# A change to a kernel

A Trainium2 kernel in Tile for eight cores. Each change is traced through the code before it is run; then its result is given, and at the end why.

## The inputs

From the reference program:

~~~python
kernel_name = 'mk_xattn_seq_d1_seqx_r2_7e8176'
_drawn_inputs = setup_float32
def setup_float32(seed: int=0):
    np.random.seed(seed)
    _w = jnp.asarray
    def _rec_inputs():
        import jax
        import jax.numpy as jnp
        _rk = jax.random.key(0)
        x = -0.000125 + 0.9999 * jax.random.normal(jax.random.fold_in(_rk, 1), (16, 100, 512), jnp.float32)
        _lenS = 100 - jax.random.randint(jax.random.fold_in(_rk, 7), (16,), 0, max(1, 100 // 4) + 1, jnp.int32)
        _lenS2 = 722 - jax.random.randint(jax.random.fold_in(_rk, 8), (16,), 0, max(1, 722 // 4) + 1, jnp.int32)
        _ctx_512P = jax.random.normal(jax.random.fold_in(_rk, 11), (16, 16, 256), jnp.float32)
        _ctx_512c = jax.random.dirichlet(jax.random.fold_in(_rk, 511), 0.3 * jnp.ones((16,), jnp.float32), (16, 722))
        _ctx_512t = jnp.einsum('bsk,bkd->bsd', _ctx_512c, _ctx_512P)
        _ctx_512t = _ctx_512t * jax.lax.rsqrt(jnp.mean(jnp.square(_ctx_512t)) + 1e-12) * 0.953939
        ctx_512 = 0.000227908 + 0.99994 * (_ctx_512t + 0.3 * jax.random.normal(jax.random.fold_in(_rk, 611), (16, 722, 256), jnp.float32))
        return (x, ctx_512)
    x, ctx_512 = _rec_inputs()
    def _L0_xattn_setup():
        import jax, jax.numpy as jnp
        import numpy as np
        B, T, E = (8, 2048, 512)
        M, L = (128, 256)
        EPS = 1e-06
        key = jax.random.key(0)
        ks = jax.random.split(key, 5)
        return {'emb': jax.random.normal(ks[0], (B, T, E), dtype=jnp.float32), 'latent': jax.random.normal(ks[1], (B, M, L), dtype=jnp.float32), 'Wq': jax.random.normal(ks[2], (E, E), dtype=jnp.float32) * (1.0 / np.sqrt(E)), 'bq': jnp.zeros((E,), dtype=jnp.float32), 'Wk': jax.random.normal(ks[3], (L, E), dtype=jnp.float32) * (1.0 / np.sqrt(L)), 'bk': jnp.zeros((E,), dtype=jnp.float32), 'Wv': jax.random.normal(ks[4], (L, E), dtype=jnp.float32) * (1.0 / np.sqrt(L)), 'bv': jnp.zeros((E,), dtype=jnp.float32), 'gamma': jnp.ones((E,), dtype=jnp.float32), 'beta': jnp.zeros((E,), dtype=jnp.float32)}
    _L0_xattn_all = _L0_xattn_setup()
    _L0_xattn_in = {k: v for k, v in _L0_xattn_all.items() if k in ('Wq', 'bq', 'Wk', 'bk', 'Wv', 'bv', 'gamma', 'beta')}
    del _L0_xattn_all
    return {'x': x, 'ctx_512': ctx_512, 'L0_xattn_Wq': _L0_xattn_in['Wq'], 'L0_xattn_bq': _L0_xattn_in['bq'], 'L0_xattn_Wk': _L0_xattn_in['Wk'], 'L0_xattn_bk': _L0_xattn_in['bk'], 'L0_xattn_Wv': _L0_xattn_in['Wv'], 'L0_xattn_bv': _L0_xattn_in['bv'], 'L0_xattn_gamma': _L0_xattn_in['gamma'], 'L0_xattn_beta': _L0_xattn_in['beta']}
def setup_float32(seed=0):
    import zlib
    import numpy as np
    out = dict(_drawn_inputs(seed))
    spreads = {'L0_xattn_bq': (0.0, 0.1),
     'L0_xattn_bk': (0.0, 0.1),
     'L0_xattn_bv': (0.0, 0.1),
     'L0_xattn_gamma': (1.0, 0.2),
     'L0_xattn_beta': (0.0, 0.1)}
    factors = {}
    for name, (base, spread) in spreads.items():
        noise = np.random.default_rng([zlib.crc32(name.encode()), seed]).standard_normal(out[name].shape)
        drawn = base * np.exp(spread * noise) if base else spread * noise
        out[name] = jnp.asarray(drawn.astype(out[name].dtype))
    for name, factor in factors.items():
        out[name] = (out[name] * factor).astype(out[name].dtype)
    return out
def setup_inputs():
    return {k: jnp.asarray(v).astype(jnp.bfloat16) for k, v in setup_float32(0).items()}
~~~

## The kernel

This version passes the check below.

~~~python
import math
from contextlib import ExitStack
import concourse.tile as tile
from concourse import bass, mybir
from concourse.libnrt import PhysicalAddress, logical_to_physical_core_id
from concourse.replica_groups import get_dma_mask_from_physical
FP32 = mybir.dt.float32
BF16 = mybir.dt.bfloat16
AF = mybir.ActivationFunctionType
ALU = mybir.AluOpType
AX = mybir.AxisListType
ET = mybir.EngineType
T, E, L, M, NB = 100, 512, 256, 722, 2
NJ = 6
P = 121
FULL = 120
SCALE = 1.0 / math.sqrt(E)
EPS = 1e-6
def input_shard_spec():
    return {
        "x": (("core_a", "core_b", "hbm"), None, None),
        "ctx_512": (("core_a", "core_b", "hbm"), None, None),
    }
def _phys_of(logical):
    return PhysicalAddress.from_phys(logical_to_physical_core_id(logical))
def kernel(tc: tile.TileContext, ins: dict, outs: list) -> None:
    nc = tc.nc
    with ExitStack() as st:
        _body(nc, tc, ins, outs, st)
def _body(nc, tc, ins, outs, st):
    x, ctx = ins["x"], ins["ctx_512"]
    wq, wk, wv = ins["L0_xattn_Wq"], ins["L0_xattn_Wk"], ins["L0_xattn_Wv"]
    bq, bk, bv = ins["L0_xattn_bq"], ins["L0_xattn_bk"], ins["L0_xattn_bv"]
    gamma, beta = ins["L0_xattn_gamma"], ins["L0_xattn_beta"]
    out = outs[0]
    PS = bass.MemoryType.PSUM
    H = E // 2
    sb = st.enter_context(tc.tile_pool(name="sb", bufs=1))
    ps_t = st.enter_context(tc.tile_pool(name="ps_t", bufs=2, space=PS))
    ps_a = st.enter_context(tc.tile_pool(name="ps_a", bufs=2, space=PS))
    ps_b = st.enter_context(tc.tile_pool(name="ps_b", bufs=2, space=PS))
    ps_y = st.enter_context(tc.tile_pool(name="ps_y", bufs=2, space=PS))
    x_n = sb.tile([T, NB, E], BF16, name="x_n")
    wq_n = [sb.tile([128, 4, 256], BF16, name=f"wq_n{h}") for h in range(2)]
    wk_n = sb.tile([128, 2, E], BF16, name="wk_n")
    wv_n = sb.tile([128, 3, E], BF16, name="wv_n")
    ctx_n = [sb.tile([128, NJ, L], BF16, name=f"ctx_n{b}") for b in range(NB)]
    bq_c = sb.tile([128, 2, 2], BF16, name="bq_c")
    bk_c = sb.tile([128, 2, 2], BF16, name="bk_c")
    gam = sb.tile([T, E], BF16, name="gam")
    bet = sb.tile([T, E], BF16, name="bet")
    ident = sb.tile([128, 128], BF16, name="ident")
    ones = sb.tile([128, 128], BF16, name="ones")
    inv128 = sb.tile([128, 128], BF16, name="inv128")
    junk = sb.tile([128, E], BF16, name="junk")
    gath = [sb.tile([T, 8, E], BF16, name=f"gath{b}") for b in range(NB)]
    coll = st.enter_context(tc.collective(replica_groups=[list(range(8))], shared_outs=[g[:, 1:8, :] for g in gath], sems=8))
    with tc.manual_schedule():
        nc.scalar.preload_act_table_set("natural_log_exp_and_others")
        nc.scalar.dma_start(out=bq_c[:], in_=bq[:].rearrange("(h p i) -> p h i", h=2, i=2))
        nc.scalar.dma_start(out=bk_c[:], in_=bk[:].rearrange("(h p i) -> p h i", h=2, i=2))
        nc.sync.dma_start(out=x_n[:], in_=x.rearrange("b t e -> t b e"))
        nc.vector.memset(ones[:], 1.0)
        nc.vector.memset(wv_n[:, 2, :], 0.0)
        nc.gpsimd.dma_start(out=wv_n[0:1, 2, :], in_=bv[:].rearrange("(o f) -> o f", o=1))
        nc.gpsimd.memset(ident[:], 0.0)
        nc.gpsimd.affine_select(out=ident[:], in_=ident[:], compare_op=ALU.not_equal, fill=1.0,
                                base=0, pattern=[[-1, 128]], channel_multiplier=1)
        nc.vector.memset(inv128[:], 1.0 / 128)
        for b in range(NB):
            nc.vector.memset(ctx_n[b][96:128, 2:NJ, :], 0.0)
        def load_wq(h):
            nc.sync.dma_start(out=wq_n[h][:], in_=wq[:, 256 * h:256 * (h + 1)].rearrange("(k p) f -> p k f", p=128))
        load_wq(0)
        nc.sync.dma_start(out=wk_n[:], in_=wk.rearrange("(c p) f -> p c f", p=128))
        load_wq(1)
        def load_ctx(b, lo, hi):
            nc.sync.dma_start(out=ctx_n[b][0:FULL, lo:hi, :],
                              in_=ctx[b, 0:FULL * NJ, :].rearrange("(p j) l -> p j l", j=NJ)[:, lo:hi, :])
        def load_ctx_rest(b, eng):
            eng.dma_start(out=ctx_n[b][FULL:P, 0:2, :],
                          in_=ctx[b, FULL * NJ:M, :].rearrange("(p j) l -> p j l", p=1))
        load_ctx(0, 0, 3)
        nc.sync.dma_start(out=wv_n[:, 0:2, :], in_=wv.rearrange("(c p) f -> p c f", p=128))
        load_ctx(0, 3, NJ)
        load_ctx_rest(0, nc.gpsimd)
        load_ctx_rest(1, nc.gpsimd)
        load_ctx(1, 0, NJ)
        nc.sync.dma_start(out=gam[:], in_=gamma[:].partition_broadcast(T))
        nc.sync.dma_start(out=bet[:], in_=beta[:].partition_broadcast(T))
        wu = ps_y.tile([128, 512], FP32, name="y")
        def warm(n, dst):
            for i in range(n):
                nc.tensor.matmul(dst[:].rearrange("p (a b) -> p a b", b=128), ones[:],
                                 ones[:].unsqueeze(1).to_broadcast([128, 4, 128]), start=True, stop=True)
        warm(5, wu)
        xT = sb.tile([128, 4, NB, T], BF16, name="xT")
        nms = sb.tile([T, NB], FP32, name="nms")
        x_c = sb.tile([T, NB, E], BF16, name="x_c")
        for b in range(NB):
            pt = ps_t.tile([128, 4, T], BF16, name="pt")
            for k in range(4):
                nc.tensor.transpose(pt[:, k, :], x_n[:, b, k * 128:(k + 1) * 128], ident[:T, :T])
            nc.vector.tensor_copy(xT[:, :, b, :], pt[:])
            nc.scalar.activation(junk[:T], x_n[:, b, :], AF.Copy, scale=-1.0 / E, accum_out=nms[:, b:b + 1])
        for b in range(NB):
            nc.vector.tensor_scalar(x_c[:, b, :], x_n[:, b, :], nms[:, b:b + 1], None, ALU.add)
        qT = sb.tile([128, 4, NB * T], BF16, name="qT")
        pms = {}
        def q_mm(c):
            h, i = divmod(c, 2)
            pool = ps_a if h == 0 else ps_b
            pms[c] = pool.tile([128, NB * T], FP32, name="pa" if h == 0 else "pb")
            for bs in ([slice(0, 1), slice(1, 2)] if h == 0 else [slice(0, 2)]):
                for k in range(4):
                    nc.tensor.matmul(pms[c][:, bs.start * T:bs.stop * T], wq_n[h][:, k, i::2], xT[:, k, bs, :],
                                     start=(k == 0), stop=(k == 3))
            if i == 0:
                nc.vector.tensor_scalar(qT[:, c, :], pms[c][:], bq_c[:, h, i:i + 1], None, ALU.add)
            else:
                nc.scalar.activation(qT[:, c, :], pms[c][:], AF.Identity, bias=bq_c[:, h, i:i + 1])
        cT = [sb.tile([128, 2, NJ, P], BF16, name=f"cT{b}") for b in range(NB)]
        w = [sb.tile([P, NJ, T], BF16, name=f"w{b}") for b in range(NB)]
        wn = [sb.tile([P, NJ, T], BF16, name=f"wn{b}") for b in range(NB)]
        nmx = [sb.tile([P, NJ], FP32, name=f"nmx{b}") for b in range(NB)]
        sm = [sb.tile([P, NJ], FP32, name=f"sm{b}") for b in range(NB)]
        rs = [sb.tile([P, NJ], FP32, name=f"rs{b}") for b in range(NB)]
        wcT = [sb.tile([128, 3, T], BF16, name=f"wcT{b}") for b in range(NB)]
        ss = [sb.tile([T, 2], FP32, name=f"ss{b}") for b in range(NB)]
        sse = [sb.tile([T, 1], FP32, name=f"sse{b}") for b in range(NB)]
        lnv = [sb.tile([T, 1], FP32, name=f"lnv{b}") for b in range(NB)]
        rstd = [sb.tile([T, 1], FP32, name=f"rstd{b}") for b in range(NB)]
        yg = [sb.tile([T, E], BF16, name=f"yg{b}") for b in range(NB)]
        ys, pws, scs = {}, {}, {}
        def ctx_T(b, h, mid=None):
            pt = ps_t.tile([128, 2, 3, 122], BF16, name="pt")
            hs = slice(3 * h, 3 * h + 3)
            for l in range(2):
                for i in range(3):
                    nc.tensor.transpose(pt[:, l, i, :P], ctx_n[b][:P, 3 * h + i, l * 128:(l + 1) * 128], ident[:P, :P])
            if mid is None:
                nc.vector.tensor_copy(cT[b][:, :, hs, :], pt[:, :, :, :P])
            else:
                nc.vector.tensor_copy(cT[b][:, 0, hs, :], pt[:, 0, :, :P])
                mid()
                nc.vector.tensor_copy(cT[b][:, 1, hs, :], pt[:, 1, :, :P])
        def scores(b, h):
            alt = (b, h) == (1, 0)
            sc = (ps_y if alt else ps_b).tile([P, 3, T], FP32, name="y" if alt else "pb")
            scs[b, h] = sc
            tsl = slice(b * T, (b + 1) * T)
            for l in range(2):
                for i in range(3):
                    nc.tensor.matmul(sc[:, i, :], cT[b][:, l, 3 * h + i, :], qpT[:, l, tsl],
                                     start=(i == 0 and l == 0), stop=False)
            nc.tensor.matmul(sc[:], inv128[:, :P], cb[:, tsl].unsqueeze(1).to_broadcast([128, 3, T]),
                             start=False, stop=True)
        def smax(b, lo, hi):
            h, i = divmod(lo, 3)
            nc.vector.tensor_reduce(nmx[b][:, lo:hi], scs[b, h][:, i:i + hi - lo, :], AX.X, ALU.max, negate=True)
        def sexp(b, h):
            for i in range(3):
                j = 3 * h + i
                nc.scalar.activation(w[b][:, j, :], scs[b, h][:, i, :], AF.Exp, bias=nmx[b][:, j:j + 1],
                                     accum_out=sm[b][:, j:j + 1])
        def recip(b, lo, hi):
            nc.vector.reciprocal(rs[b][:, lo:hi], sm[b][:, lo:hi])
        def snorm(b, lo, hi, eng):
            if hi - lo == 1 and eng is nc.vector:
                eng.tensor_scalar(wn[b][:, lo, :], w[b][:, lo, :], rs[b][:, lo:hi], None, ALU.mult)
            else:
                eng.tensor_tensor(wn[b][:, lo:hi, :], w[b][:, lo:hi, :],
                                  rs[b][:, lo:hi].unsqueeze(2).to_broadcast([P, hi - lo, T]), ALU.mult)
        def wctx(b, lo, hi):
            if lo == 0:
                pws[b, 0] = ps_a.tile([128, T], FP32, name="pa")
                pws[b, 1] = ps_a.tile([128, 2, T], FP32, name="pa")
            for j in range(lo, hi):
                k = P if j < 2 else FULL
                for l in (1, 2, 0):
                    lhs = ctx_n[b][:k, j, l * 128:(l + 1) * 128] if l < 2 else ones[:k, :128]
                    dst = pws[b, 0][:] if l == 0 else pws[b, 1][:, l - 1, :]
                    nc.tensor.matmul(dst, lhs, wn[b][:k, j, :], start=(j == 0 and l < 2), stop=(j == NJ - 1 and l != 1))
        def y_alloc(b):
            for e in range(2):
                ys[b, e] = (ps_t if b == 0 else ps_y).tile([128, E], FP32, name="pt" if b == 0 else "y")
        def y_res(b):
            for e in range(2):
                nc.tensor.matmul(ys[b, e][:T, :H], ident[:T, :T], x_c[:, b, e * H:(e + 1) * H], start=True, stop=False)
        def evict_w(b):
            nc.vector.tensor_copy(wcT[b][:, 1:3, :], pws[b, 1][:])
            if b == 0:
                nc.vector.tensor_copy(wcT[b][:, 0, :], pws[b, 0][:])
            else:
                nc.scalar.copy(wcT[b][:, 0, :], pws[b, 0][:])
        def y_val(b):
            for e in range(2):
                es = slice(e * H, (e + 1) * H)
                for l in (1, 2, 0):
                    nc.tensor.matmul(ys[b, e][:T, :H], wcT[b][:, l, :], wv_c[:, l, es], start=False, stop=(l == 0))
        def sq(b, e):
            nc.scalar.activation(junk[:T, :H], ys[b, e][:T, :H], AF.Square, scale=1.0 / math.sqrt(E),
                                 accum_out=ss[b][:, e:e + 1])
        def ygm(b, e):
            nc.vector.tensor_tensor(yg[b][:, e * H:(e + 1) * H], ys[b, e][:T, :H], gam[:, e * H:(e + 1) * H], ALU.mult)
        def sse_(b):
            nc.vector.tensor_scalar(sse[b][:], ss[b][:, 0:1], EPS, None, ALU.add)
        def rstd_(b):
            nc.scalar.activation(lnv[b][:], ss[b][:, 1:2], AF.Ln, bias=sse[b][:])
            nc.scalar.activation(rstd[b][:], lnv[b][:], AF.Exp, scale=-0.5)
        def ln_out(b):
            for e in range(2):
                es = slice(e * H, (e + 1) * H)
                nc.vector.scalar_tensor_tensor(gath[b][:, 0, es], yg[b][:, es], rstd[b][:], bet[:, es], ALU.mult, ALU.add)
        qpT = sb.tile([128, 2, NB * T], BF16, name="qpT")
        cb = sb.tile([128, NB * T], BF16, name="cb")
        wvs = sb.tile([128, 3], FP32, name="wvs")
        wv_c = sb.tile([128, 3, E], BF16, name="wv_c")
        def rowsum_v(c):
            nc.vector.tensor_scalar(wv_c[:, c, :], wv_n[:, c, :], -1.0 / E, None, ALU.mult, ALU.add,
                                    accum_out=wvs[:, c:c + 1])
        q_mm(0)
        q_mm(1)
        rowsum_v(2)
        wkT = sb.tile([128, 4, 2, 128], BF16, name="wkT")
        for h in range(2):
            pt = ps_t.tile([128, 2, 2, 128], BF16, name="pt")
            for i in range(2):
                for l in range(2):
                    nc.tensor.transpose(pt[:, i, l, :], wk_n[:, l, 256 * h + i:256 * (h + 1):2], ident[:])
            if h == 0:
                nc.vector.tensor_copy(wkT[:, 0:2, :, :], pt[:])
            else:
                nc.scalar.copy(wkT[:, 2:4, :, :], pt[:])
        q_mm(2)
        q_mm(3)
        pq = [ps_a.tile([128, NB * T], FP32, name="pa") for l in range(2)]
        def qp_mm(c):
            for l in range(2):
                nc.tensor.matmul(pq[l][:], wkT[:, c, l, :], qT[:, c, :], start=(c == 0), stop=(c == 3))
        pc = ps_y.tile([128, NB * T], FP32, name="y")
        def pc_mm(c):
            h, i = divmod(c, 2)
            nc.tensor.matmul(pc[:], bk_c[:, h, i:i + 1].to_broadcast([128, 128]), qT[:, c, :],
                             start=(c == 0), stop=(c == 3))
        rowsum_v(1)
        ctx_T(0, 0)
        qp_mm(0)
        qp_mm(1)
        qp_mm(2)
        qp_mm(3)
        for c in range(4):
            pc_mm(c)
        nc.scalar.mul(qpT[:, 0, :], pq[0][:], SCALE)
        nc.vector.tensor_scalar(qpT[:, 1, :], pq[1][:], SCALE, None, ALU.mult)
        nc.scalar.mul(cb[:], pc[:], SCALE)
        rowsum_v(0)
        for c in (2, 1, 0):
            nc.gpsimd.tensor_tensor(wv_c[:, c, :], wv_n[:, c, :], wvs[:, c:c + 1].to_broadcast([128, E]), ALU.add)
        for l in range(2):
            pt = ps_t.tile([128, 3, 122], BF16, name="pt")
            for i in range(3):
                nc.tensor.transpose(pt[:, i, :P], ctx_n[0][:P, 3 + i, l * 128:(l + 1) * 128], ident[:P, :P])
            if l == 0:
                nc.vector.tensor_copy(cT[0][:, l, 3:6, :], pt[:, :, :P])
            else:
                nc.scalar.copy(cT[0][:, l, 3:6, :], pt[:, :, :P])
        scores(0, 0)
        smax(0, 0, 3)
        sexp(0, 0)
        ctx_T(1, 0)
        scores(0, 1)
        smax(0, 3, 6)
        sexp(0, 1)
        ctx_T(1, 1, lambda: recip(0, 0, 3))
        snorm(0, 0, 3, nc.gpsimd)
        scores(1, 0)
        smax(1, 0, 3)
        sexp(1, 0)
        recip(0, 3, 5)
        scores(1, 1)
        wctx(0, 0, 3)
        snorm(0, 3, 5, nc.vector)
        recip(0, 5, 6)
        wctx(0, 3, 5)
        smax(1, 3, 6)
        sexp(1, 1)
        snorm(0, 5, 6, nc.vector)
        wctx(0, 5, 6)
        y_alloc(0)
        y_alloc(1)
        y_res(0)
        y_res(1)
        recip(1, 0, 3)
        snorm(1, 0, 3, nc.gpsimd)
        evict_w(0)
        y_val(0)
        recip(1, 3, 5)
        wctx(1, 0, 3)
        snorm(1, 3, 5, nc.vector)
        recip(1, 5, 6)
        wctx(1, 3, 5)
        snorm(1, 5, 6, nc.vector)
        wctx(1, 5, 6)
        sq(0, 0)
        sq(0, 1)
        ygm(0, 0)
        sse_(0)
        ygm(0, 1)
        rstd_(0)
        evict_w(1)
        ln_out(0)
        y_val(1)
        sq(1, 0)
        ygm(1, 0)
        sse_(1)
        sq(1, 1)
        rstd_(1)
        ygm(1, 1)
        ln_out(1)
    out_v = out[:, :, :].rearrange("(r b) t e -> b t r e", b=NB)
    pieces = [(0, slice(0, H)), (0, slice(H, E)), (1, slice(0, H)), (1, slice(H, E))]
    for arm in tc.SwitchCoreId([ET.Pool, ET.SP], n=128):
        rank = arm.logical % 8
        pa = [_phys_of(arm.logical - rank + r) for r in range(8)]
        if rank == 0:
            coll.wait_entry_barrier(synchronizes=[])
            n = [bin(get_dma_mask_from_physical(p.phys, arm.pa.phys)).count("1") for p in pa]
            for i, (b, es) in enumerate(pieces):
                if i % 2 == 0:
                    nc.sync.dma_start(out=out_v[b, :, 0, :], in_=gath[b][:, 0, :])
                for g in range(2):
                    lo, hi = (1, 4) if g == 0 else (4, 8)
                    coll.wait_inc(coll.sems[2 * i + g], sum(n[lo:hi]), acquire=[gath[b][:, lo:hi, es]])
                    nc.sync.dma_start(out=out_v[b, :, lo:hi, es], in_=gath[b][:, lo:hi, es])
        else:
            g = 0 if rank < 4 else 1
            for i, (b, es) in enumerate(pieces):
                coll.remote_dma(gath[b][:, rank, es], gath[b][:, 0, es], remote_sem=coll.sems[2 * i + g],
                                pid=pa[0].pnc, routing_id=pa[0].rid,
                                dma_engine_mask=get_dma_mask_from_physical(arm.pa.phys, pa[0].phys))
~~~

## The check

Each version is built for the chip and then run in the instruction-level simulator with its race detector on. The run must end, and the outputs must be finite and agree with the reference within bounds. A version can fail by a data race, a semaphore race, a deadlock, NaN or inf, wrong values, a read of memory that it has not written, or a refusal by the build. The simulator fills memory that was never written with NaN and refuses most reads of bytes that still belong to an earlier tile. Tile gives a tile its slot at its first write; tiles of one tag take their slots in the order in which the code first writes them, while other ready work may be reordered; a deadlock over slots is found when the kernel is built.

## Change 1, to the kernel above

~~~diff
--- before.py
+++ after.py
@@ -206,8 +206,7 @@
         def sse_(b):
             nc.vector.tensor_scalar(sse[b][:], ss[b][:, 0:1], EPS, None, ALU.add)
         def rstd_(b):
-            nc.scalar.activation(lnv[b][:], ss[b][:, 1:2], AF.Ln, bias=sse[b][:])
-            nc.scalar.activation(rstd[b][:], lnv[b][:], AF.Exp, scale=-0.5)
+            nc.gpsimd.tensor_scalar(rstd[b][:], ss[b][:, 1:2], sse[b][:], -0.5, ALU.add, ALU.pow)
         def ln_out(b):
             for e in range(2):
                 es = slice(e * H, (e + 1) * H)
@@ -283,9 +282,9 @@
         snorm(0, 3, 5, nc.vector)
         recip(0, 5, 6)
         wctx(0, 3, 5)
+        snorm(0, 5, 6, nc.vector)
         smax(1, 3, 6)
         sexp(1, 1)
-        snorm(0, 5, 6, nc.vector)
         wctx(0, 5, 6)
         y_alloc(0)
         y_alloc(1)
~~~

### Trace

1. The diff, hunk by hunk.
 - Hunk 1, `rstd_`: two ScalarE activations (Ln into `lnv[b]`, Exp into `rstd[b]`) become one `nc.gpsimd.tensor_scalar` with add then pow. It touches `ss[b][:, 1:2]`, `sse[b]` and `rstd[b]`, all SBUF FP32 `[100, 1]`. `lnv[b]` loses its only writer and reader.
 - Hunk 2: `snorm(0, 5, 6, nc.vector)` moves ahead of `smax(1, 3, 6)` and `sexp(1, 1)`. It touches `wn[0]`, `w[0]`, `rs[0]` and the VectorE order. No pool tag, PSUM tile or semaphore of `coll` changes.

2. Values of the new `rstd_`. Formerly ln(ss1 + sse), then exp(-0.5·that), which is (ss1 + sse)^-0.5. Now `ALU.add` with `sse[b]`, then `ALU.pow` with -0.5 gives the same expression. `sse_` sets sse = ss0 + 1e-6. Each `sq` uses scale 1/sqrt(512), so ss0 + ss1 is the mean square over 512 columns. The base is at least 1e-6 and is normally of order one, so pow meets no negative or zero base. The value agrees.

3. Operand legality on GpSimd. Could any operand lie in PSUM, which GpSimd cannot reach? `ss`, `sse` and `rstd` all come from `sb.tile`, so all are SBUF. The input is `[100, 1]` FP32, the pointer scalar `sse[b][:]` is `[100, 1]` FP32, the second scalar an immediate, and the output FP32 `[100, 1]`. All start at partition 0. Mixed pointer and immediate scalars already appear on VectorE in `scalar_tensor_tensor` style; whether Pool evaluates `pow` is not stated by the Trainium skill. The printed lines contain no refusal of it, so this remains the residual risk of the build.

4. Ordering of the new reads. For b = 0: `sq(0, 0)`, `sq(0, 1)`, `ygm(0, 0)`, `sse_(0)`, `ygm(0, 1)`, `rstd_(0)`. Column 1 of `ss[0]` is written by ScalarE in `sq(0, 1)`, and `sse[0]` by VectorE in `sse_(0)`; both writers are traced before the read. For b = 1: `sq(1, 0)`, `ygm(1, 0)`, `sse_(1)`, `sq(1, 1)`, `rstd_(1)` likewise. Tile derives the semaphores from these tile accesses, so Pool waits on ScalarE and VectorE. `ln_out` then reads `rstd[b]` on VectorE and gains a wait on Pool.

5. Does removing the activations drop a wait that something else used? Ln read `ss` and `sse` and wrote `lnv`; nothing else reads `lnv`. The ScalarE neighbours `sq(1, 0)` and `sq(1, 1)` carry their own dependencies on `ys[1, e]`. Both use `junk[:T, :H]` on the same engine, and that reuse is traced as before. The table set preloaded still covers Exp; Square already ran under it.

6. `lnv[b]` is now never written. Tile gives a slot at the first write, so an untouched tile holds no slot, and with `bufs=1` and separate names no later tile waits for it. No read of `lnv` remains. That closes the uninitialised-read question.

7. Hunk 2's operands. `snorm(0, 5, 6, nc.vector)` reads `rs[0][:, 5:6]`, written by `recip(0, 5, 6)` two calls earlier, and `w[0][:, 5, :]`, written by `sexp(0, 1)` much earlier. It writes `wn[0][:, 5, :]`, read by `wctx(0, 5, 6)` later. Every writer still precedes its reader. With hi - lo = 1 it takes the `tensor_scalar` branch, unchanged.

8. Can the new order close a cycle? VectorE now runs recip(0,5,6), snorm(0,5,6), smax(1,3,6). The snorm needs only `sexp(0, 1)`, which precedes `sexp(1, 1)` on ScalarE. `smax(1, 3, 6)` needs `scores(1, 1)`, which is traced on PE before `wctx(0, 0, 3)`, and waits for nothing after the snorm. `sexp(1, 1)` waits for that smax. No edge returns.

9. The Pool queue at the tail. Earlier Pool work includes the `wv_c` adds, `snorm(0, 0, 3)` and `snorm(1, 0, 3)`; `rstd_(0)` follows. Could it block `snorm(1, 0, 3)`? That call is traced earlier, so it is ahead. Then `rstd_(0)` waits on `sq(0, 1)`, which needs `y_val(0)`, which needs `wv_c` and `evict_w(0)`, all independent of later Pool work. `rstd_(1)` needs `y_val(1)`, which needs `evict_w(1)`, traced between. After that the Pool arm issues the remote DMAs, whose source `gath[b][:, 0, es]` depends on `ln_out`. The chain runs forward only.

10. Weighing. The riskiest new access is the Pool read of `ss[b][:, 1:2]` and `sse[b]` across engines, closed by the tracked writes in `sq` and `sse_`. Arithmetic is equivalent and the move keeps its producers ahead. The remaining doubt is a build refusal of add with pow on GpSimd, which no printed line supports. The forecast is a pass.

Verdict before the run: it passes the check (chance of passing: 83 in 100).

### Result

The version was refused by the build.

~~~text
AssertionError: tensor_scalar on nc.gpsimd: op0=add and op1=pow must each be one of bypass, add, subtract, mult, max, min, is_equal, is_gt, is_ge, is_le, is_lt, the Pool engine's TENSOR_SCALAR op set (neuron-cc: NCC_IXCG966 "Instruction engine check failed (Pool)"; a bit-vector op pair is a Vector-engine-only form there, NCC_IBIR766). not_equal and the bit-vector ops run on nc.vector.tensor_scalar; divide, pow, mod and abs_max on neither engine's tensor_scalar
~~~

## Why change 1 failed

Another version passed the same check. Against the failing version (the hunks that bear on the fault; 4 others are left out):

~~~diff
--- before.py
+++ after.py
@@ -206,7 +208,8 @@
         def sse_(b):
             nc.vector.tensor_scalar(sse[b][:], ss[b][:, 0:1], EPS, None, ALU.add)
         def rstd_(b):
-            nc.gpsimd.tensor_scalar(rstd[b][:], ss[b][:, 1:2], sse[b][:], -0.5, ALU.add, ALU.pow)
+            nc.scalar.activation(lnv[b][:], ss[b][:, 1:2], AF.Ln, bias=sse[b][:])
+            nc.scalar.activation(rstd[b][:], lnv[b][:], AF.Exp, scale=-0.5)
         def ln_out(b):
             for e in range(2):
                 es = slice(e * H, (e + 1) * H)
~~~

`rstd_` in the failing version issues `nc.gpsimd.tensor_scalar(rstd[b][:], ss[b][:, 1:2], sse[b][:], -0.5, ALU.add, ALU.pow)`. The builder checks both ops of a `tensor_scalar` on `nc.gpsimd`. `op0=add` is in the permitted set, `op1=pow` is not, so the first call, `rstd_(0)`, raises the assertion. Operand shapes, memory and values play no part.

The deciding rule comes from the message: each op must be one of bypass, add, subtract, mult, max, min or the listed comparisons. It adds that `pow` runs on neither engine's `tensor_scalar`, so moving the call to VectorE would not help.

The repair's `rstd_` hunk removes the instruction and restores the ScalarE pair `AF.Ln` with `bias=sse[b][:]` and `AF.Exp` with `scale=-0.5`. That is a cure: (ss1 + sse)^-0.5 is computed as exp(-0.5·ln(ss1 + sse)), with no illegal op left. The change's second hunk, the moved `snorm(0, 5, 6, nc.vector)`, is not named by the message, and the printed repair hunk does not touch it; whether one of the four hunks left out does is not shown.

On a chip. The build refuses this version, so no program exists and nothing reaches a chip.

The trace in hindsight. Step 3 went wrong. It reached the right place, noted that "whether Pool evaluates `pow` is not stated by the Trainium skill", then closed with "The printed lines contain no refusal of it". Absence of a refusal was taken as permission, and step 10 repeated it as a doubt "which no printed line supports".

The printed code held a warning, though not the rule itself. Every other `tensor_scalar` stands on `nc.vector` with `ALU.add` or `ALU.mult`, Pool's arithmetic is `tensor_tensor` with those two ops, and the power was written as Ln then Exp on ScalarE. So both the instruction on Pool and the op were new, and a chance of 83 in 100 was too high for an op whose support on that engine nothing printed showed.

Step 3 also erred in saying that mixed pointer and immediate scalars appear in `scalar_tensor_tensor`: that call takes the pointer `rstd[b][:]` and the tensor `bet[:, es]`, with no immediate. The ordering steps 4, 7 and 8 hold on recount, but could not decide a build refusal.

To carry over. When a change moves arithmetic to another engine, check each ALU op against that engine's permitted set for that very instruction. Equal algebra and SBUF operands do not make `pow` legal in a Pool `tensor_scalar`.
